# A change to a kernel

A Trainium2 kernel in raw Bass. Each change is traced through the code before it is run; then its result is given, and at the end why.

## The kernel

This version passes the check below.

~~~python
from contextlib import ExitStack
import numpy as np
import concourse.bass as bass
from concourse import mybir
F32 = mybir.dt.float32
F16 = mybir.dt.float16
BF16 = mybir.dt.bfloat16
F32R = mybir.dt.float32r
U32 = mybir.dt.uint32
ALU = mybir.AluOpType
ACT = mybir.ActivationFunctionType
P = 128
Q = 32
NQ = P // Q
BANK = 512
ONE_HOT_VOCAB = 1000
F16_EXACT = 2048.0
MAX_ONE_HOT = 10
VP = 125
VQ = ONE_HOT_VOCAB // VP
TR = 3
ACT_FIRST = 7
PR = 3
ER = 3
IW = 2
HS = VQ // IW
WARM = (20, 9, 12)
PART_FROM = 2
IR = 3
FULL_DMA = VP // 16 * 16
def pair_blocks(nf, spare):
    blocks, j = [], 1
    while j < nf:
        rows = min(2, nf - j)
        if rows + 1 <= nf - j and spare - 3 >= (nf - j - 3 + 1) // 2:
            rows = 3
        spare -= rows * (rows - 1) // 2
        blocks.append((j, j + rows, j + rows - 1))
        j += rows
    assert spare >= 0
    return blocks
def runs(features):
    out = []
    for i, f in enumerate(features):
        if out and out[-1][1] + out[-1][2] == f:
            out[-1][2] += 1
        else:
            out.append([i, f, 1])
    return out
def build(nc, dense_ctx, ids, tables, w_top1, b_top1, w_top2, b_top2, w_top3, consts, y):
    B, NF = ids.shape
    D = tables[0].shape[1]
    ND = dense_ctx.shape[1]
    N1, N2 = w_top1.shape[1], w_top2.shape[1]
    M1, M2 = N1 // P, N2 // P
    CH = B // P
    assert D == P and NF <= Q
    one_hot = [f for f in range(NF) if tables[f].shape[0] == ONE_HOT_VOCAB][-MAX_ONE_HOT:]
    part_n = len(one_hot) - 1
    NO = len(one_hot)
    look_from = [0] * part_n + [PART_FROM * P]
    gathered = [f for f in range(NF) if f not in one_hot] + [one_hot[part_n]]
    NG = len(gathered)
    batches = [[gathered[i:i + BANK // P] for i in range(0, NG, BANK // P)] for c in range(CH)]
    for c in range(PART_FROM, CH):
        del batches[c][-1][-1]
    NB = len(batches[0])
    assert all(all(b) for b in batches)
    pairs = NF * (NF - 1) // 2
    KT = -(-(pairs + ND) // P)
    blocks = pair_blocks(NF, KT * P - pairs - ND)
    starts = [sum((j1 - j0) * w for j0, j1, w in blocks[:n]) for n in range(len(blocks) + 1)]
    K1 = starts[-1] + ND
    tiles = [(g * P, min((g + 1) * P, K1)) for g in range(KT)]
    spb = Q // 2
    assert spb * NF <= BANK and KT * P <= BANK and len(tiles) == KT
    with ExitStack() as ctx:
        def sb(name, shape, dt=F32):
            return ctx.enter_context(nc.sbuf_tensor(name, shape, dt))
        def psum(name, shape):
            return ctx.enter_context(nc.psum_tensor(name, shape, F32))
        def sem(name):
            return ctx.enter_context(nc.semaphore(name))
        cst = sb("cst", [P, P + VQ])
        ident, row_no = cst[:, 0:P], cst[:, P:P + VQ]
        ids_sb = sb("ids_sb", [P, CH, NF], ids.dtype)
        ids_f = sb("ids_f", [P, CH, NF])
        ids_t = sb("ids_t", [NF, B], F16)
        ident16 = sb("ident16", [NF, NF], F16)
        warm = sb("warm", [P, P], BF16)
        emb = sb("emb", [P, ER, NG, D])
        emb_t = sb("emb_t", [P, B, NF])
        table = sb("table", [P, TR, VQ, D])
        hi = sb("hi", [P, PR, VQ, D], F32R)
        lo = sb("lo", [P, PR, VQ, D], F32R)
        id_row = sb("id_row", [P, IR, IW, B])
        hot = sb("hot", [P, 2, VQ, B], F32R)
        z = sb("z", [P, 2, NF, Q])
        zc = sb("zc", [P, CH, KT * P])
        zt = sb("zt", [P, KT, B])
        w1 = sb("w1", [P, KT, N1])
        w2 = sb("w2", [P, M1, N2])
        w3 = sb("w3", [P, M2])
        b1 = sb("b1", [P, M1])
        b2 = sb("b2", [P, M2])
        h1 = sb("h1", [P, M1, B])
        h2 = sb("h2", [P, M2, B])
        y_row = sb("y_row", [1, B])
        ps_emb = psum("ps_emb", [P, 2, BANK])
        ps_gram = psum("ps_gram", [P, 2, BANK])
        ps_z = psum("ps_z", [P, BANK])
        ps_bc = psum("ps_bc", [P, BANK])
        ps_acc = psum("ps_acc", [P, 2, BANK])
        ids_in = sem("ids_in")
        cst_in = sem("cst_in")
        dense_in = sem("dense_in")
        w_in = sem("w_in")
        table_in = [sem(f"table_in{n}") for n in range(NO)]
        rows_in = [[sem(f"rows_in{c}_{i}") for i in range(NB)] for c in range(CH)]
        y_out = sem("y_out")
        w1_zero = sem("w1_zero")
        init_done = sem("init_done")
        ids_f_ready = sem("ids_f_ready")
        ids_t_done = sem("ids_t_done")
        ids_t_ready = sem("ids_t_ready")
        bcast_done = sem("bcast_done")
        id_row_ready = sem("id_row_ready")
        hi_ready = sem("hi_ready")
        lo_ready = sem("lo_ready")
        hot_ready = sem("hot_ready")
        hot_used = sem("hot_used")
        acc_done = sem("acc_done")
        acc_read = sem("acc_read")
        emb_tr = sem("emb_tr")
        emb_read = [sem("emb_read_dve"), sem("emb_read_act")]
        gram_done = sem("gram_done")
        z_ready = sem("z_ready")
        zc_dve = sem("zc_dve")
        zc_act = sem("zc_act")
        zt_done = sem("zt_done")
        zt_ready = sem("zt_ready")
        ranges = [(c * P, (c + 1) * P) for c in range(CH)]
        USES = M1 + M2 + 1
        mine = {"dve": range(0, len(blocks) * 2 // 3), "act": range(len(blocks) * 2 // 3, len(blocks))}
        w1_rows = []
        for at, (j0, j1, w) in zip(starts, blocks):
            w1_rows += [(at + (j - j0) * w, j * (j - 1) // 2, j) for j in range(j0, j1)]
        w1_rows.append((starts[-1], pairs, ND))
        w1_rows = [(max(at, a), first + max(at, a) - at, min(at + n, b) - max(at, a))
                   for at, first, n in w1_rows for a, b in tiles if at < b and at + n > a]
        steps = []
        def prepare(n, what):
            if n < NO:
                steps.append((what, n))
        def turns(n):
            for _ in range(n):
                t = sum(s[0] == "turn" for s in steps)
                steps.append(("turn", t // NB, t % NB))
        steps += [("parts", 0), ("ids", 0), ("hot", 0), ("ids", 1), ("parts", 1), ("hot", 1)]
        for n in range(NO):
            prepare(n + 2, "parts")
            steps.append(("look", n))
            prepare(n + 2, "ids")
            prepare(n + 2, "hot")
            if n >= 2:
                turns(1)
        turns(2 * NB - (NO - 2))
        steps += [("gram", 0), ("products", 0), ("compact", 0)]
        turns(2)
        steps += [("gram", 1), ("zt", 0), ("products", 1)]
        turns(1)
        steps += [("first", 0), ("compact", 1), ("second", 0, 0), ("second", 0, 1), ("zt", 1), ("last", 0), ("first", 1)]
        turns(2)
        steps += [("second", 1, 0), ("gram", 2), ("products", 2), ("second", 1, 1), ("compact", 2)]
        turns(1)
        steps += [("last", 1), ("zt", 2)]
        turns(2)
        steps += [("first", 2)]
        turns(2)
        steps += [("second", 2, 0), ("gram", 3), ("products", 3), ("compact", 3), ("second", 2, 1), ("zt", 3), ("last", 2),
                  ("first", 3), ("second", 3, 0), ("second", 3, 1), ("last", 3)]
        assert steps.count(("turn", CH - 1, NB - 1)) == 1
        def copier(t):
            return 1 if t < ACT_FIRST or t % 2 else 0
        def copies(t, who):
            return sum(copier(x) == who for x in range(t))
        weight_count = 16 * (len(w1_rows) + 4)
        block = ctx.enter_context(nc.Block())
        @block.sync
        def _(sp):
            sp.dma_start(ids_sb[:], ids.rearrange("(c p) f -> p c f", p=P)).then_inc(ids_in, 16)
            for n, f in enumerate(one_hot):
                if n >= TR:
                    sp.wait_ge(lo_ready, n - TR + 1)
                src = tables[f].rearrange("(p q) d -> p q d", q=VQ)
                for a, b in ((0, FULL_DMA), (FULL_DMA, VP)):
                    sp.dma_start(table[a:b, n % TR], src[a:b]).then_inc(table_in[n], 16)
            sp.dma_start(zc[:, :, starts[-1]:K1], dense_ctx.rearrange("(c p) e -> p c e", p=P)
                         ).then_inc(dense_in, 16)
            with nc.allow_non_contiguous_dma(reason="biases and last weights, one value per partition"):
                sp.dma_start(b1[:], b_top1.rearrange("(m p) -> p m", p=P)).then_inc(w_in, 16)
                sp.dma_start(b2[:], b_top2.rearrange("(m p) -> p m", p=P)).then_inc(w_in, 16)
                sp.dma_start(w3[:], w_top3.rearrange("(m p) o -> p (m o)", p=P)).then_inc(w_in, 16)
            sp.dma_start(w2[:], w_top2.rearrange("(m p) n -> p m n", p=P)).then_inc(w_in, 16)
            sp.wait_ge(w1_zero, 1)
            for at, first, n in w1_rows:
                g, p0 = at // P, at % P
                sp.dma_start(w1[p0:p0 + n, g, :], w_top1[first:first + n, :]).then_inc(w_in, 16)
            for r, (b0, bn) in enumerate(ranges):
                sp.wait_ge(acc_read, NO + USES * (r + 1))
                sp.dma_start(y[b0:bn, :].rearrange("b o -> o b"), y_row[0:1, b0:bn]).then_inc(y_out, 16)
            sp.wait_ge(y_out, 16 * len(ranges))
        @block.gpsimd
        def _(pool):
            pool.memset(w1[:], 0.0).then_inc(w1_zero, 1)
            pool.wait_ge(ids_in, 16)
            for c in range(CH):
                for i, batch in enumerate(batches[c]):
                    if c >= ER:
                        pool.wait_ge(emb_tr, (c - ER) * NB + i + 1)
                    for s, f in enumerate(batch):
                        index = ids_sb[:, c, f:f + 1].bitcast(U32)
                        pool.indirect_dma_start(emb[:, c % ER, i * (BANK // P) + s, :], None, tables[f],
                                                bass.IndirectOffsetOnAxis(ap=index, axis=0)
                                                ).then_inc(rows_in[c][i], 16)
        def emb_t_copy(eng_copy, c, i):
            src = ps_emb[:, (c * NB + i) % 2, :].rearrange("p (f b) -> p b f", b=P)
            for at, f, n in runs(batches[c][i]):
                last = eng_copy(emb_t[:, c * P:(c + 1) * P, f:f + n], src[:, :, at:at + n])
            return last
        def compact(eng_copy, c, n):
            j0, j1, w = blocks[n]
            return eng_copy(zc[:, c, starts[n]:starts[n + 1]].rearrange("p (j i) -> p j i", i=w), z[:, c % 2, j0:j1, 0:w])
        @block.tensor
        def _(pe):
            def keep_warm(n):
                for _ in range(n):
                    pe.matmul(ps_emb[:, 0, 0:P], warm[:], warm[:], start=True, stop=True)
            def turn_ids():
                pe.wait_ge(cst_in, 16)
                pe.wait_ge(init_done, 2)
                pe.wait_ge(ids_f_ready, 1)
                for c in range(CH):
                    last = pe.transpose(ps_z[0:NF, c * P:(c + 1) * P], ids_f[:, c, :], ident)
                last.then_inc(ids_t_done, 1)
            def broadcast_ids(n):
                pe.wait_ge(ids_t_ready, 1)
                if n >= 2:
                    pe.wait_ge(id_row_ready, n - 1)
                f = one_hot[n]
                pe.matmul((ps_z, ps_bc)[n % 2][:, 0:B], ident16[:, f:f + 1].to_broadcast([NF, P]), ids_t[:, :],
                          start=True, stop=True).then_inc(bcast_done, 1)
            def look_up(n):
                b0 = look_from[n]
                if n == 0:
                    keep_warm(WARM[2])
                pe.wait_ge(lo_ready, n + 1)
                if n >= 2:
                    pe.wait_ge(acc_read, n - 1)
                for k in range(HS):
                    pe.wait_ge(hot_ready, HS * n + k + 1)
                    for q in range(IW * k, IW * (k + 1)):
                        for part in (hi, lo):
                            last = pe.matmul(ps_acc[:, n % 2, b0:B], part[0:VP, n % PR, q, :], hot[0:VP, n % 2, q, b0:B],
                                             start=(q == 0 and part is hi), stop=(q == VQ - 1 and part is lo))
                    if k < HS - 1:
                        last.then_inc(hot_used, 1)
                last.then_inc(acc_done, 1)
            def turn_rows(c, i):
                t = c * NB + i
                pe.wait_ge(cst_in, 16)
                pe.wait_ge(rows_in[c][i], 16 * len(batches[c][i]))
                if t >= 2:
                    pe.wait_ge(emb_read[copier(t - 2)], copies(t - 1, copier(t - 2)))
                for s in range(len(batches[c][i])):
                    last = pe.transpose(ps_emb[:, t % 2, s * P:(s + 1) * P], emb[:, c % ER, i * (BANK // P) + s, :], ident)
                last.then_inc(emb_tr, 1)
            def gram(c):
                if c == 0:
                    pe.wait_ge(init_done, 3)
                    pe.wait_ge(acc_read, NO)
                else:
                    pe.wait_ge(z_ready, c)
                for who in range(2):
                    if copies((c + 1) * NB, who):
                        pe.wait_ge(emb_read[who], copies((c + 1) * NB, who))
                for s in range(Q):
                    for k in range(NQ):
                        e = emb_t[:, c * P + k * Q + s, :]
                        out = ps_gram[k * Q:k * Q + NF, s // spb, s % spb * NF:(s % spb + 1) * NF]
                        last = pe.matmul(out, e, e, start=True, stop=True, tile_position=(0, k * Q))
                last.then_inc(gram_done, 1)
            def turn_products(c):
                pe.wait_ge(zc_dve, c + 1)
                pe.wait_ge(zc_act, c + 1)
                if c == 0:
                    pe.wait_ge(dense_in, 16)
                    pe.wait_ge(id_row_ready, NO)
                else:
                    pe.wait_ge(zt_ready, KT * c)
                for g, (a, b) in enumerate(tiles):
                    last = pe.transpose(ps_z[0:b - a, g * P:(g + 1) * P], zc[:, c, a:b], ident)
                last.then_inc(zt_done, 1)
            def first_layer(r):
                b0, bn = ranges[r]
                n = bn - b0
                u = NO + USES * r
                pe.wait_ge(w_in, weight_count)
                for m in range(M1):
                    if u >= 2:
                        pe.wait_ge(acc_read, u - 1)
                    for g, (a, b) in enumerate(tiles):
                        if m == 0:
                            pe.wait_ge(zt_ready, KT * r + g + 1)
                        last = pe.matmul(ps_acc[:, u % 2, 0:n], w1[0:b - a, g, m * P:(m + 1) * P], zt[0:b - a, g, b0:bn],
                                         start=(g == 0), stop=(g == KT - 1))
                    last.then_inc(acc_done, 1)
                    u += 1
            def second_layer(r, m2):
                b0, bn = ranges[r]
                n = bn - b0
                u = NO + USES * r + M1 + m2
                pe.wait_ge(acc_read, u - 1)
                for m in range(M1):
                    if m2 == 0:
                        pe.wait_ge(acc_read, NO + USES * r + m + 1)
                    last = pe.matmul(ps_acc[:, u % 2, 0:n], w2[:, m, m2 * P:(m2 + 1) * P], h1[:, m, b0:bn],
                                     start=(m == 0), stop=(m == M1 - 1))
                last.then_inc(acc_done, 1)
            def last_layer(r):
                b0, bn = ranges[r]
                n = bn - b0
                u = NO + USES * r + M1 + M2
                for m2 in range(M2):
                    pe.wait_ge(acc_read, NO + USES * r + M1 + m2 + 1)
                    last = pe.matmul(ps_acc[0:1, u % 2, 0:n], w3[:, m2:m2 + 1], h2[:, m2, b0:bn],
                                     start=(m2 == 0), stop=(m2 == M2 - 1))
                last.then_inc(acc_done, 1)
            pe.wait_ge(init_done, 1)
            keep_warm(WARM[0])
            turn_ids()
            keep_warm(WARM[1])
            take = {"ids": broadcast_ids, "look": look_up, "turn": turn_rows, "gram": gram, "zt": turn_products,
                    "first": first_layer, "second": second_layer, "last": last_layer}
            for what, *which in steps:
                if what in take:
                    take[what](*which)
        @block.vector
        def _(dve):
            def low_part(n):
                dve.wait_ge(hi_ready, n + 1)
                if n >= PR:
                    dve.wait_ge(acc_done, n - PR + 1)
                dve.tensor_tensor(lo[0:VP, n % PR], table[0:VP, n % TR], hi[0:VP, n % PR].bitcast(F32),
                                  ALU.subtract).then_inc(lo_ready, 1)
            def make_hot(n):
                b0 = look_from[n]
                dve.wait_ge(id_row_ready, n + 1)
                if n == 0:
                    dve.wait_ge(cst_in, 16)
                for k in range(HS):
                    if n >= 2:
                        if k < HS - 1:
                            dve.wait_ge(hot_used, (HS - 1) * (n - 2) + k + 1)
                        else:
                            dve.wait_ge(acc_done, n - 1)
                    dve.tensor_scalar(hot[0:VP, n % 2, IW * k:IW * (k + 1), b0:B], id_row[0:VP, n % IR, :, b0:B],
                                      row_no[0:VP, IW * k:IW * k + 1], None, ALU.is_equal).then_inc(hot_ready, 1)
            def copy_rows(c, i):
                t = c * NB + i
                if copier(t) == 0:
                    dve.wait_ge(emb_tr, t + 1)
                    emb_t_copy(dve.tensor_copy, c, i).then_inc(emb_read[0], 1)
            def products(c):
                dve.wait_ge(gram_done, c + 1)
                if c >= 2:
                    dve.wait_ge(zc_act, c - 1)
                src = ps_gram[:, :, 0:spb * NF].rearrange("p h (s j) -> p j h s", j=NF)
                dve.transpose(z[:, c % 2, 1:NF, :], src[:, 1:NF]).then_inc(z_ready, 1)
                dve.wait_ge(z_ready, c + 1)
                for n in mine["dve"]:
                    last = compact(dve.tensor_copy, c, n)
                last.then_inc(zc_dve, 1)
            def copy_zt(c):
                dve.wait_ge(zt_done, c + 1)
                for g, (a, b) in enumerate(tiles):
                    dve.tensor_copy(zt[0:b - a, g, c * P:(c + 1) * P], ps_z[0:b - a, g * P:(g + 1) * P]
                                    ).then_inc(zt_ready, 1)
            dve.memset(warm[:], 0.0).then_inc(init_done, 1)
            dve.memset(ps_z[:], 0.0).then_inc(init_done, 1)
            dve.memset(ps_gram[:], 0.0).then_inc(init_done, 1)
            dve.wait_ge(ids_in, 16)
            dve.tensor_copy(ids_f[:], ids_sb[:]).then_inc(ids_f_ready, 1)
            dve.wait_ge(cst_in, 16)
            dve.tensor_copy(ident16[:], ident[0:NF, 0:NF])
            dve.wait_ge(ids_t_done, 1)
            dve.tensor_scalar(ids_t[:], ps_z[0:NF, 0:B], F16_EXACT, None, ALU.min).then_inc(ids_t_ready, 1)
            take = {"parts": low_part, "hot": make_hot, "turn": copy_rows, "products": products, "zt": copy_zt}
            for what, *which in steps:
                if what in take:
                    take[what](*which)
        @block.scalar
        def _(act):
            def copy(out, in_):
                return act.activation(out, in_, ACT.Copy)
            def high_part(n):
                act.wait_ge(table_in[n], 32)
                if n >= PR:
                    act.wait_ge(acc_done, n - PR + 1)
                copy(hi[0:VP, n % PR], table[0:VP, n % TR]).then_inc(hi_ready, 1)
            def copy_id_row(n):
                act.wait_ge(bcast_done, n + 1)
                if n >= IR:
                    act.wait_ge(hot_ready, HS * (n - IR + 1))
                for k in range(IW):
                    last = act.activation(id_row[:, n % IR, k, :], (ps_z, ps_bc)[n % 2][:, 0:B], ACT.Copy, bias=float(-k))
                last.then_inc(id_row_ready, 1)
            def looked_up(n):
                act.wait_ge(acc_done, n + 1)
                b0 = look_from[n]
                copy(emb_t[:, b0:B, one_hot[n]], ps_acc[:, n % 2, b0:B]).then_inc(acc_read, 1)
            def copy_rows(c, i):
                t = c * NB + i
                if copier(t) == 1:
                    act.wait_ge(emb_tr, t + 1)
                    emb_t_copy(copy, c, i).then_inc(emb_read[1], 1)
            def compact_products(c):
                act.wait_ge(z_ready, c + 1)
                for n in mine["act"]:
                    last = compact(copy, c, n)
                last.then_inc(zc_act, 1)
            def first_layer(r):
                b0, bn = ranges[r]
                n = bn - b0
                u = NO + USES * r
                if r == 0:
                    act.wait_ge(w_in, weight_count)
                for m in range(M1):
                    act.wait_ge(acc_done, u + 1)
                    act.activation(h1[:, m, b0:bn], ps_acc[:, u % 2, 0:n], ACT.Relu,
                                   bias=b1[:, m:m + 1]).then_inc(acc_read, 1)
                    u += 1
            def second_layer(r, m2):
                b0, bn = ranges[r]
                n = bn - b0
                u = NO + USES * r + M1 + m2
                act.wait_ge(acc_done, u + 1)
                act.activation(h2[:, m2, b0:bn], ps_acc[:, u % 2, 0:n], ACT.Relu,
                               bias=b2[:, m2:m2 + 1]).then_inc(acc_read, 1)
            def last_layer(r):
                b0, bn = ranges[r]
                n = bn - b0
                u = NO + USES * r + M1 + M2
                act.wait_ge(acc_done, u + 1)
                copy(y_row[0:1, b0:bn], ps_acc[0:1, u % 2, 0:n]).then_inc(acc_read, 1)
            act.dma_start(cst[:], consts).then_inc(cst_in, 16)
            take = {"ids": copy_id_row, "parts": high_part, "look": looked_up, "turn": copy_rows,
                    "compact": compact_products, "first": first_layer, "second": second_layer, "last": last_layer}
            for what, *which in steps:
                if what in take:
                    take[what](*which)
N_TABLES = 27
_INS = ["dense_ctx", "ids"] + [f"tbl_{f}" for f in range(N_TABLES)] + ["W_top1", "b_top1", "W_top2", "b_top2", "W_top3"]
def kernel(**inputs):
    import numpy as _np
    import concourse.bacc as _bacc
    from concourse import mybir as _mybir
    from concourse.bass_utils import run_bass_kernel_spmd as _run
    nc = _bacc.Bacc("TRN2", target_bir_lowering=False, num_devices=1)
    arrays, aps = {}, {}
    def give(name, a):
        arrays[f"in_{name}"] = a
        aps[name] = nc.dram_tensor(f"in_{name}", a.shape, _mybir.dt.from_np(a.dtype), kind="ExternalInput").ap()
    for name in _INS:
        give(name, _np.ascontiguousarray(inputs[name]))
    give("consts", _np.concatenate([_np.eye(P, dtype=_np.float32),
                                    _np.arange(P * VQ, dtype=_np.float32).reshape(P, VQ)], axis=1))
    batch = inputs["ids"].shape[0]
    y = nc.dram_tensor("out_y", (batch, 1), _mybir.dt.float32, kind="ExternalOutput").ap()
    build(nc, aps["dense_ctx"], aps["ids"], [aps[f"tbl_{f}"] for f in range(N_TABLES)], aps["W_top1"], aps["b_top1"],
          aps["W_top2"], aps["b_top2"], aps["W_top3"], aps["consts"], y)
    r = _run(nc, [arrays], core_ids=[0])
    return r.results[0]["out_y"]
~~~

## The check

Each version is built for the chip and then run in the instruction-level simulator with its race detector on. The run must end, and the outputs must be finite and agree with the reference within bounds. A version can fail by a data race, a semaphore race, a deadlock, NaN or inf, wrong values, a read of memory that it has not written, or a refusal by the build. The simulator fills memory that was never written with NaN and refuses most reads of bytes that still belong to an earlier tile.

## Change 1, to the kernel above

~~~diff
--- before.py
+++ after.py
@@ -70,8 +70,10 @@
     KT = -(-(pairs + ND) // P)
     blocks = pair_blocks(NF, KT * P - pairs - ND)
     starts = [sum((j1 - j0) * w for j0, j1, w in blocks[:n]) for n in range(len(blocks) + 1)]
+    early = sum(at < P for at in starts[:-1])
     K1 = starts[-1] + ND
     tiles = [(g * P, min((g + 1) * P, K1)) for g in range(KT)]
+    tile_sets = (range(0, 1), range(1, KT))
     spb = Q // 2
     assert spb * NF <= BANK and KT * P <= BANK and len(tiles) == KT
     with ExitStack() as ctx:
@@ -141,7 +143,10 @@
         zt_ready = sem("zt_ready")
         ranges = [(c * P, (c + 1) * P) for c in range(CH)]
         USES = M1 + M2 + 1
-        mine = {"dve": range(0, len(blocks) * 2 // 3), "act": range(len(blocks) * 2 // 3, len(blocks))}
+        parts = [(1, blocks[early][0]), (blocks[early][0], NF)]
+        late = early + (len(blocks) - early + 1) // 2
+        dve_blocks = [range(0, early), range(early, late)]
+        act_blocks = range(late, len(blocks))
         w1_rows = []
         for at, (j0, j1, w) in zip(starts, blocks):
             w1_rows += [(at + (j - j0) * w, j * (j - 1) // 2, j) for j in range(j0, j1)]
@@ -167,18 +172,18 @@
         turns(2 * NB - (NO - 2))
         steps += [("gram", 0), ("products", 0), ("compact", 0)]
         turns(2)
-        steps += [("gram", 1), ("zt", 0), ("products", 1)]
+        steps += [("gram", 1), ("zt", 0, 0), ("zt", 0, 1), ("products", 1)]
         turns(1)
-        steps += [("first", 0), ("compact", 1), ("second", 0, 0), ("second", 0, 1), ("zt", 1), ("last", 0), ("first", 1)]
+        steps += [("first", 0), ("compact", 1), ("second", 0, 0), ("second", 0, 1), ("zt", 1, 0), ("zt", 1, 1), ("last", 0), ("first", 1)]
         turns(2)
         steps += [("second", 1, 0), ("gram", 2), ("products", 2), ("second", 1, 1), ("compact", 2)]
         turns(1)
-        steps += [("last", 1), ("zt", 2)]
+        steps += [("last", 1), ("zt", 2, 0), ("zt", 2, 1)]
         turns(2)
         steps += [("first", 2)]
         turns(2)
-        steps += [("second", 2, 0), ("gram", 3), ("products", 3), ("compact", 3), ("second", 2, 1), ("zt", 3), ("last", 2),
-                  ("first", 3), ("second", 3, 0), ("second", 3, 1), ("last", 3)]
+        steps += [("second", 2, 0), ("gram", 3), ("products", 3), ("second", 2, 1), ("last", 2), ("zt", 3, 0),
+                  ("compact", 3), ("first", 3), ("zt", 3, 1), ("second", 3, 0), ("second", 3, 1), ("last", 3)]
         assert steps.count(("turn", CH - 1, NB - 1)) == 1
         def copier(t):
             return 1 if t < ACT_FIRST or t % 2 else 0
@@ -280,7 +285,7 @@
                     pe.wait_ge(init_done, 3)
                     pe.wait_ge(acc_read, NO)
                 else:
-                    pe.wait_ge(z_ready, c)
+                    pe.wait_ge(z_ready, 2 * c)
                 for who in range(2):
                     if copies((c + 1) * NB, who):
                         pe.wait_ge(emb_read[who], copies((c + 1) * NB, who))
@@ -290,15 +295,18 @@
                         out = ps_gram[k * Q:k * Q + NF, s // spb, s % spb * NF:(s % spb + 1) * NF]
                         last = pe.matmul(out, e, e, start=True, stop=True, tile_position=(0, k * Q))
                 last.then_inc(gram_done, 1)
-            def turn_products(c):
-                pe.wait_ge(zc_dve, c + 1)
-                pe.wait_ge(zc_act, c + 1)
-                if c == 0:
+            def turn_products(c, late):
+                pe.wait_ge(zc_dve, 2 * c + late + 1)
+                if late:
+                    pe.wait_ge(zc_act, c + 1)
+                if late:
                     pe.wait_ge(dense_in, 16)
+                elif c == 0:
                     pe.wait_ge(id_row_ready, NO)
                 else:
                     pe.wait_ge(zt_ready, KT * c)
-                for g, (a, b) in enumerate(tiles):
+                for g in tile_sets[late]:
+                    a, b = tiles[g]
                     last = pe.transpose(ps_z[0:b - a, g * P:(g + 1) * P], zc[:, c, a:b], ident)
                 last.then_inc(zt_done, 1)
             def first_layer(r):
@@ -306,16 +314,33 @@
                 n = bn - b0
                 u = NO + USES * r
                 pe.wait_ge(w_in, weight_count)
+                def product(m, g, at):
+                    a, b = tiles[g]
+                    return pe.matmul(ps_acc[:, (u + m) % 2, at:at + n], w1[0:b - a, g, m * P:(m + 1) * P],
+                                     zt[0:b - a, g, b0:bn], start=(g == 0), stop=(g == KT - 1))
+                if r < len(ranges) - 1:
+                    for m in range(M1):
+                        pe.wait_ge(acc_read, u + m - 1)
+                        for g in range(KT):
+                            if m == 0:
+                                pe.wait_ge(zt_ready, KT * r + g + 1)
+                            last = product(m, g, 0)
+                        last.then_inc(acc_done, 1)
+                    return
                 for m in range(M1):
-                    if u >= 2:
-                        pe.wait_ge(acc_read, u - 1)
-                    for g, (a, b) in enumerate(tiles):
+                    if m == 0:
+                        pe.wait_ge(zt_ready, KT * r + 1)
+                    if m < 2:
+                        pe.wait_ge(acc_read, u + m - 1)
+                    if m == 2:
+                        turn_products(r, 1)
+                    product(m, 0, m // 2 * n)
+                for m in range(M1):
+                    for g in range(1, KT):
                         if m == 0:
                             pe.wait_ge(zt_ready, KT * r + g + 1)
-                        last = pe.matmul(ps_acc[:, u % 2, 0:n], w1[0:b - a, g, m * P:(m + 1) * P], zt[0:b - a, g, b0:bn],
-                                         start=(g == 0), stop=(g == KT - 1))
+                        last = product(m, g, m // 2 * n)
                     last.then_inc(acc_done, 1)
-                    u += 1
             def second_layer(r, m2):
                 b0, bn = ranges[r]
                 n = bn - b0
@@ -340,7 +365,10 @@
             keep_warm(WARM[0])
             turn_ids()
             keep_warm(WARM[1])
-            take = {"ids": broadcast_ids, "look": look_up, "turn": turn_rows, "gram": gram, "zt": turn_products,
+            def turn_products_now(c, late):
+                if not (late and c == CH - 1):
+                    turn_products(c, late)
+            take = {"ids": broadcast_ids, "look": look_up, "turn": turn_rows, "gram": gram, "zt": turn_products_now,
                     "first": first_layer, "second": second_layer, "last": last_layer}
             for what, *which in steps:
                 if what in take:
@@ -376,14 +404,18 @@
                 if c >= 2:
                     dve.wait_ge(zc_act, c - 1)
                 src = ps_gram[:, :, 0:spb * NF].rearrange("p h (s j) -> p j h s", j=NF)
-                dve.transpose(z[:, c % 2, 1:NF, :], src[:, 1:NF]).then_inc(z_ready, 1)
-                dve.wait_ge(z_ready, c + 1)
-                for n in mine["dve"]:
-                    last = compact(dve.tensor_copy, c, n)
-                last.then_inc(zc_dve, 1)
-            def copy_zt(c):
-                dve.wait_ge(zt_done, c + 1)
-                for g, (a, b) in enumerate(tiles):
+                for part, (j0, j1) in enumerate(parts):
+                    dve.transpose(z[:, c % 2, j0:j1, :], src[:, j0:j1]).then_inc(z_ready, 1)
+                    dve.wait_ge(z_ready, 2 * c + part + 1)
+                    for n in dve_blocks[part]:
+                        last = compact(dve.tensor_copy, c, n)
+                    last.then_inc(zc_dve, 1)
+            def copy_zt(c, late):
+                if c == CH - 1 and not late:
+                    return
+                dve.wait_ge(zt_done, 2 * c + late + 1)
+                for g in tile_sets[late]:
+                    a, b = tiles[g]
                     dve.tensor_copy(zt[0:b - a, g, c * P:(c + 1) * P], ps_z[0:b - a, g * P:(g + 1) * P]
                                     ).then_inc(zt_ready, 1)
             dve.memset(warm[:], 0.0).then_inc(init_done, 1)
@@ -425,10 +457,15 @@
                     act.wait_ge(emb_tr, t + 1)
                     emb_t_copy(copy, c, i).then_inc(emb_read[1], 1)
             def compact_products(c):
-                act.wait_ge(z_ready, c + 1)
-                for n in mine["act"]:
+                act.wait_ge(z_ready, 2 * c + 2)
+                for n in act_blocks:
                     last = compact(copy, c, n)
                 last.then_inc(zc_act, 1)
+            def copy_zt(c, late):
+                if c < CH - 1 or late:
+                    return
+                act.wait_ge(zt_done, 2 * c + 1)
+                copy(zt[:, 0, c * P:(c + 1) * P], ps_z[:, 0:P]).then_inc(zt_ready, 1)
             def first_layer(r):
                 b0, bn = ranges[r]
                 n = bn - b0
@@ -436,8 +473,9 @@
                 if r == 0:
                     act.wait_ge(w_in, weight_count)
                 for m in range(M1):
+                    at = m // 2 * n if r == len(ranges) - 1 else 0
                     act.wait_ge(acc_done, u + 1)
-                    act.activation(h1[:, m, b0:bn], ps_acc[:, u % 2, 0:n], ACT.Relu,
+                    act.activation(h1[:, m, b0:bn], ps_acc[:, u % 2, at:at + n], ACT.Relu,
                                    bias=b1[:, m:m + 1]).then_inc(acc_read, 1)
                     u += 1
             def second_layer(r, m2):
@@ -455,7 +493,7 @@
                 copy(y_row[0:1, b0:bn], ps_acc[0:1, u % 2, 0:n]).then_inc(acc_read, 1)
             act.dma_start(cst[:], consts).then_inc(cst_in, 16)
             take = {"ids": copy_id_row, "parts": high_part, "look": looked_up, "turn": copy_rows,
-                    "compact": compact_products, "first": first_layer, "second": second_layer, "last": last_layer}
+                    "compact": compact_products, "zt": copy_zt, "first": first_layer, "second": second_layer, "last": last_layer}
             for what, *which in steps:
                 if what in take:
                     take[what](*which)
~~~

### Trace

1. Hunks in order.
 - `early`, `tile_sets`: product tile 0 is split from tiles 1..KT-1.
 - `parts`, `dve_blocks`, `act_blocks`: the blocks are divided anew between DVE and ACT.
 - `steps`: `zt` gets a second index. For chunk 3, `zt 3,0` precedes `compact 3`, and `first 3` precedes `zt 3,1`.
 - `gram`: waits `z_ready >= 2*c`.
 - `turn_products(c, late)`: touches `ps_z`, `zc`, `zc_dve`, `zc_act`, `zt_done`.
 - PE `first_layer`: the last range gets its own form, with several groups in each `ps_acc` bank at column `m // 2 * n`.
 - `turn_products_now`: skips the late turn of chunk 3.
 - DVE `products`: two transposes and two `zc_dve` increments.
 - `copy_zt`: split by tile set; ACT takes tile 0 of chunk 3.
 - ACT `first_layer`: reads `ps_acc` at `at`.

2. Shapes. `N_TABLES = 27` gives NF = 27, pairs = 351 and P = 128. The steps name chunks 0..3 and `second` 0 and 1, so CH = 4, B = 512, M2 = 2. KT is 3 or 4, because `KT * P <= BANK`; `w_top1` and ND are not printed. `m // 2 * n` and `if m == 2` imply M1 > 2, probably 4. With M1 = 4, USES = 7 and the last range has u = NO + 21.

3. Does tile 0 need a block that is not compacted yet? `early` counts the blocks starting below 128, so `starts[early] >= 128`. Part 0 transposes j from 1 to `blocks[early][0]`, which covers those blocks, and `dve_blocks[0]` is `range(0, early)`. All 128 columns of tile 0 are written before `zc_dve` reaches 2c+1. For late tiles, `zc_dve >= 2c+2`, `zc_act >= c+1` and `dense_in` cover the rest.

4. z counts. DVE increments `z_ready` to 1, 2 for chunk 0 and 7, 8 for chunk 3. Gram 1 waits for 2 and gram 3 for 6, so both parts of the previous chunk have left `ps_gram`. ACT waits `2 * c + 2`, after both parts. Rewriting z slot 0 at c = 2 waits `zc_act >= 1`; DVE's own earlier readers of that slot come before it on a strict FIFO queue, and the later waits on PE progress stand between. That part holds.

5. `zt_ready` now has two producers. Take KT = 3. DVE brings it to 9 over chunks 0..2. PE's `zt 3,0` waits `zt_ready >= 9`, then brings `zt_done` to 7; ACT waits for 7 and adds one, giving 10. PE waits `KT * r + 1` = 10 before the late turn, whose `zt_done` 8 releases DVE. The increments are chained, so each wait has only one possible set; with KT = 4 the numbers are 12 and 13.

6. Deadlock at the tail? PE: `gram 3`, `second 2,1`, `last 2`, `zt 3,0`, then `first 3` with the late turn inside. ACT: `second 2,1`, `last 2`, `zt 3,0`, `compact 3`, `first 3`. `zc_act` 4 comes from `compact 3`, before ACT waits on `first 3`. DVE finishes `products 3` and meets `zt_done >= 8` once the late turn runs. Nothing closes a cycle provided M1 > 2. `first_layer` waits `u + m - 1` on `acc_read`: u-1 and u, which free both banks.

7. Banks with reader and writer together. For chunk 0, PE signals `zt_done` 1 and goes on to write `ps_z` columns 128 and up; the late turn has no `zt_ready` wait. DVE meanwhile may copy `ps_z[:, 0:P]`. The bytes are disjoint but both lie in one 2 KiB bank. The Trainium skill (PSUM page) says two engines in one bank and quadrant collide even at disjoint columns. The same happens in the second loop of the last range: ACT reads m = 0 while PE may write m = 2 of that bank. No printed wait orders these. Whether the detector compares bytes or banks is not settled by the printed lines. This stays open as a possible race.

8. Do the groups in the last range keep their sums? The first loop runs `product(m, 0, m // 2 * n)` with `start=(g == 0)`:
 - m = 0: bank u%2, columns 0..127, start True.
 - m = 1: the other bank, columns 0..127, start True.
 - m = 2: bank u%2 again, columns 128..255, start True.
 - m = 3: the other bank, columns 128..255, start True.
 None of these groups is finished; their g = 1.. products come only in the second loop.

9. The Trainium skill's PSUM page states that a starting matmul clears the written bits of the whole 2 KiB bank over the quadrants it writes, leaving the data. All outputs cover 128 partitions, so all four quadrants are hit. After m = 2 the bits of columns 0..127 in bank u%2 are clear, though they still hold group 0's tile 0 product. m = 3 does the same to group 1.

10. Second loop. `product(0, 1, 0)` has start False and meets clear bits, so it overwrites: `w1` tile 0 times `zt` tile 0 is lost. g = 2 finds the bits set and adds. Group 0 therefore ends as the sum over tiles 1..KT-1. Group 1 loses the same. Groups 2 and 3 follow the last start in their banks and add properly. PE matmuls complete in program order, so no schedule avoids this.

11. Does a later line repair it? ACT applies Relu with `b1` to `ps_acc[:, u % 2, at:at + n]` and stores `h1[:, m, b0:bn]`; nothing adds tile 0 again. `h1` rows m = 0 and 1 for samples 384..511 lack 128 of the interaction features, and `second_layer` and `last_layer` carry that into y. Values remain finite, since every byte read was written. Ranges 0..2 use one group per bank per use and are unaffected.

12. Remaining operands. ACT's `copy(zt[:, 0, ...], ps_z[:, 0:P])` reads fp32 PSUM into SBUF, which is legal. The column limit is (M1-1)//2·128+128 = 256 for M1 = 4, inside 512. `second 3,0` waits until all `acc_read` counts of the layer have arrived before reusing a bank.

13. Weighing. The lost tile 0 product in groups 0 and 1 is certain on every schedule. The same-bank read and write of step 7 would be met earlier if the detector works by bank, and is the main alternative. Ordering and counts otherwise hold. The forecast is a completed run whose last 128 outputs are finite and wrong.

Verdict before the run: it gives wrong values (chance of passing: 9 in 100).

### Result

The version failed with a data race.

~~~text
PsumBankConflict: PSUM bank conflict (core 0): DVE READ(ps_z) and the earlier PE WRITE(ps_z) both use PSUM bank 4, partitions 0-31, and nothing orders them: the earlier instruction is PE instruction #518 and engine DVE is only synchronized with PE instructions through #516.
Prior Instruction I-987 :  PE Matmult out=[dt.float32@ps_z_set+256:[[512, 127], [1, 128]]] in=[dt.float32@cst_set:[[136, 128], [1, 128]], dt.float32@zc_set+256:[[1536, 128], [1, 127]]] start_tensor_calc=True stop_tensor_calc=True is_transpose=True tile_size=(128, 128) tile_position=(0, 0)  update:S[zt_done]++1
Current Instruction I-1617 : DVE TensorCopy wait:S[zt_done]>=1 out=[dt.float32@zt_set:[[1536, 128], [1, 128]]] in=[dt.float32@ps_z_set:[[512, 128], [1, 128]]]  update:S[zt_ready]++1
~~~

## Trying a fix

Step 7: DVE's tile 0 copy waits `zt_done` 1, so it is ordered through PE #516; #518 transposes tile 2 into `ps_z` bank 4. A late-turn wait orders it. Separate `ps_emb` banks for groups m = 2 and 3 cure step 7's `ps_acc` overlap and step 10's lost sums.

~~~diff
--- before.py
+++ after.py
@@ -300,4 +300,5 @@
                 if late:
                     pe.wait_ge(zc_act, c + 1)
+                    pe.wait_ge(zt_ready, KT * c + 1)
                 if late:
                     pe.wait_ge(dense_in, 16)
@@ -315,7 +316,7 @@
                 u = NO + USES * r
                 pe.wait_ge(w_in, weight_count)
-                def product(m, g, at):
+                def product(m, g, acc):
                     a, b = tiles[g]
-                    return pe.matmul(ps_acc[:, (u + m) % 2, at:at + n], w1[0:b - a, g, m * P:(m + 1) * P],
+                    return pe.matmul(acc[:, (u + m) % 2, 0:n], w1[0:b - a, g, m * P:(m + 1) * P],
                                      zt[0:b - a, g, b0:bn], start=(g == 0), stop=(g == KT - 1))
                 if r < len(ranges) - 1:
@@ -325,5 +326,5 @@
                             if m == 0:
                                 pe.wait_ge(zt_ready, KT * r + g + 1)
-                            last = product(m, g, 0)
+                            last = product(m, g, ps_acc)
                         last.then_inc(acc_done, 1)
                     return
@@ -335,10 +336,10 @@
                     if m == 2:
                         turn_products(r, 1)
-                    product(m, 0, m // 2 * n)
+                    product(m, 0, (ps_acc, ps_emb)[m // 2])
                 for m in range(M1):
                     for g in range(1, KT):
                         if m == 0:
                             pe.wait_ge(zt_ready, KT * r + g + 1)
-                        last = product(m, g, m // 2 * n)
+                        last = product(m, g, (ps_acc, ps_emb)[m // 2])
                     last.then_inc(acc_done, 1)
             def second_layer(r, m2):
@@ -474,7 +475,7 @@
                     act.wait_ge(w_in, weight_count)
                 for m in range(M1):
-                    at = m // 2 * n if r == len(ranges) - 1 else 0
+                    acc = ps_emb if r == len(ranges) - 1 and m >= 2 else ps_acc
                     act.wait_ge(acc_done, u + 1)
-                    act.activation(h1[:, m, b0:bn], ps_acc[:, u % 2, at:at + n], ACT.Relu,
+                    act.activation(h1[:, m, b0:bn], acc[:, u % 2, 0:n], ACT.Relu,
                                    bias=b1[:, m:m + 1]).then_inc(acc_read, 1)
                     u += 1
~~~

The late turn now follows the tile 0 copy, whose increment brings `zt_ready` to KT * c + 1; that copy needs only the early turn, so no cycle forms. Each last-range group owns a bank. `gram` 3 has already waited for every `ps_emb` read, and no row turn follows. The bank pair assumes M1 is at most 4, as the likely space total allows. The main risk is another unprinted count or bank conflict. Chance of passing: 87 in 100.

The patched version passed the check.

The pass confirms that, with both repairs in, the run meets no conflict and the values agree; it was not run on a chip, and neither repair was tested alone. An M1 above 4 would have failed at `(ps_acc, ps_emb)[m // 2]`. The patch cures the fault. It gives up the overlap of the late transposes with the tile 0 copy; a second bank for the late tiles, such as `ps_bc`, would keep it.

## Why change 1 failed

The Trainium skill's PSUM page decides it: two engines in one bank and quadrant collide even at disjoint columns. Before the change one increment followed the last tile's transpose, and `zt_ready` held back the next turn.

A chip could be harmed too: where the two accesses overlap in time, the page gives `PSUM_COLLISION`, status 1004, and mostly wrong data for the reader.

The trace in hindsight. Step 7 found the exact pair, then left it open: "Whether the detector compares bytes or banks is not settled by the printed lines". The skill's rule that the step itself cites makes this pair a fault whichever bytes are touched, so it should have been taken as the fault. Step 13 then ranked the lost partial sum first, although the conflict arises at chunk 0, long before `first 3`.

Step 11 overstates the loss. Tile 0 has 128 columns, but some are fillers whose `w1` rows stay zero: the first block is at least two wide, and its row j = 1 gets only one row of weights. Fewer than 128 interaction features would be missing.

Step 12 overstates a wait. `second 3,0` issues its first matmul into its bank once `acc_read` reaches `u - 1`, which is M1 - 1 counts of the layer and not all of them. The last count is awaited only before the product with m = M1 - 1. In the failing version the bank is still safe, because the one read that may be outstanding is in the other `ps_acc` bank. In the patched version that read is in `ps_emb`.

The second fault, of steps 8 to 11, follows from the skill's bank-wide clearing of written bits, but no run showed it, since the first conflict ended the only run that had it. In the patched version m >= 2 of the last range goes to `ps_emb`, so no start clears an unfinished group's bits.

To carry over. When one PSUM fill is split into two signalled parts so that a reader can start early, check that the second part's writes go to another bank, go to other quadrants than the reader's, or wait for the reader. Disjoint columns in one bank and quadrant do not separate two engines.
